# A change to a kernel

A Trainium2 kernel in Tile. Each change is traced through the code before it is run; then its result is given, and at the end why.

## The inputs

From the reference program:

~~~python
kernel_name = 'mk_macaron_d4_jaxref_r8_8adc66'
~~~

The reference program's inputs, by name, type and shape:

~~~text
L0_attn_x: float32 [4, 512, 128]
L0_attn_w_qkv: float32 [384, 128]
L0_attn_w_out: float32 [128, 128]
L0_attn_rel_emb: float32 [129, 8]
L0_ffn_input_patterns: float32 [1024, 128]
L0_ffn_process_input_weights: float32 [512, 1024]
L0_ffn_process_values: float32 [512, 64]
L0_ffn_output_input_weights: float32 [1024, 64]
L0_ffn_output_patterns: float32 [1024, 128]
L1_attn_Wq: float32 [128, 128]
L1_attn_Wk: float32 [128, 128]
L1_attn_Wv: float32 [128, 128]
L1_attn_Wo: float32 [128, 128]
L1_attn_Wb: float32 [128, 16]
L1_attn_bb: float32 [16]
L1_ffn_in_proj_w: float32 [384, 128]
L1_ffn_in_proj_b: float32 [384]
L1_ffn_out_proj_w: float32 [128, 128]
L1_ffn_out_proj_b: float32 [128]
L1_ffn_gate_w: float32 [8, 128]
L1_ffn_gate_b: float32 [8]
L1_ffn_expert_w: float32 [8, 128, 128]
L1_ffn_expert_b: float32 [8, 128]
L1_ffn_ln1_w: float32 [128]
L1_ffn_ln1_b: float32 [128]
L1_ffn_ln2_w: float32 [128]
L1_ffn_ln2_b: float32 [128]
L2_attn_Wqkv: float32 [384, 128]
L2_attn_Wout: float32 [128, 128]
L2_ffn_router_w: float32 [128, 8]
L2_ffn_router_b: float32 [8]
L2_ffn_w1: float32 [8, 128, 1024]
L2_ffn_b1: float32 [8, 1024]
L2_ffn_w2: float32 [8, 512, 128]
L2_ffn_b2: float32 [8, 128]
L3_attn_Wq: float32 [128, 128]
L3_attn_bq: float32 [128]
L3_attn_Wk: float32 [128, 128]
L3_attn_bk: float32 [128]
L3_attn_Wv: float32 [128, 128]
L3_attn_bv: float32 [128]
L3_attn_Wo: float32 [128, 128]
L3_attn_bo: float32 [128]
L3_ffn_wqkv: float32 [2, 128, 1536]
L3_ffn_q_scale: float32 [2, 64]
L3_ffn_k_scale: float32 [2, 64]
L3_ffn_wo: float32 [2, 512, 128]
L3_ffn_ln_g: float32 [2, 128]
L3_ffn_ln_b: float32 [2, 128]
L3_ffn_w1: float32 [2, 128, 682]
L3_ffn_b1: float32 [2, 682]
L3_ffn_w2: float32 [2, 341, 128]
L3_ffn_b2: float32 [2, 128]
~~~

## The kernel

This version passes the check below. Parts that the changes do not touch are left out, as marked.

~~~python
import math
from collections import deque
from contextlib import contextmanager
import numpy as np
import concourse.bass as bass
import concourse.tile as tile
from concourse import mybir
from concourse._compat import with_exitstack
from concourse.bass import ts
from concourse.masks import make_identity
F32, I32 = mybir.dt.float32, mybir.dt.int32
AF = mybir.ActivationFunctionType
ALU = mybir.AluOpType
AX = mybir.AxisListType
P = 128
B, S, D, H, HD = 4, 512, 128, 16, 8
NT = B * S // P
TB = S // P
# ... lines 19 to 21 left out
SC8 = 1.0 / math.sqrt(HD)
HID = int(D * 4 * 2 / 3)
HCH = [(0, 128), (128, 128), (256, HID - 256)]
KI, KP, KO = 128, 64, 128
# ... lines 26 to 28 left out
        self.at, self.n = {}, 0
# ... lines 30 to 51 left out
WS = Columns([
    ("1a_w", 400), ("1a_wo", 128),
    ("1f_wq", 128), ("1f_wk", 128), ("1f_wv", 128), ("1f_wo", 128), ("1f_bq", 1), ("1f_bk", 1),
    ("gate", 8), ("ew", 1024), ("eb", 128),
    ("2a_q", 128), ("2a_qs", 128), ("2a_k", 128), ("2a_ks", 128), ("2a_v", 128), ("2a_o", 128),
    ("2f_rw", 8),
# ... lines 58 to 78 left out
def tile_macaron(ctx, tc, x_in, const_in, vec_in, w0_in, ws_in, ws3_in, w2f_in, w3_in, out):
# ... lines 80 to 89 left out
    def bank(tag, name):
        n = 2 if tag in "kqd" else 1
        return psum["pool"].tile([P, n * 512], F32, tag=tag, name=name, bufs=psum["bufs"][tag])
# ... lines 93 to 109 left out
    def const(name):
        return CONST(cst, name)
    CT, ST, causal, kmask, kmax = const("CT"), const("ST"), const("causal"), const("kmask"), const("kmax")
    y = keep.tile([P, NT, D], F32, name="y")
    yT = keep.tile([P, B, S], F32, name="yT")
    yTf = yT.rearrange("p b s -> p (b s)")
    last_evac = [0]
    def evac(dst, src):
        last_evac[0] ^= 1
        if last_evac[0]:
            nc.scalar.copy(dst, src)
        else:
            nc.vector.tensor_copy(dst, src)
    def mm(dst, lhsT, rhs, start=True, stop=True):
        nc.tensor.matmul(dst, lhsT=lhsT, rhs=rhs, start=start, stop=stop)
    def transpose(dst, src):
        return nc.tensor.transpose(dst, src, ident[: src.shape[0], : src.shape[0]])
    def mm_in_order(dst, lhsT, rhs, start=True, stop=True):
        tc.keep_in_program_order(nc.tensor.matmul(dst, lhsT=lhsT, rhs=rhs, start=start, stop=stop))
    def transpose_in_order(dst, src):
        tc.keep_in_program_order(transpose(dst, src))
    def bcast(ap, n):
        return ap[:, :, None].to_broadcast([ap.shape[0], ap.shape[1], n])
    def rows(ap, n):
        return ap[:, None, :].to_broadcast([ap.shape[0], n, ap.shape[1]])
    def inverse_root(sb, dst, src, name, op, c, eng=None):
# ... lines 136 to 141 left out
        for i in range(3):
            to = dst if i == 2 else yy
# ... lines 144 to 171 left out
    def statistics(src, b, eng=None):
        st = keep.tile([P, TB, 6], F32, tag="ln_st", name="ln_st", bufs=2)
        mv = keep.tile([P, TB, 2], F32, tag="ln_mv", name="ln_mv", bufs=3)
        r = keep.tile([P, TB], F32, tag="ln_r", name="ln_r", bufs=3)
        for t in range(TB):
            nc.vector.bn_stats(st[:, t, :], src[:, b * TB + t, :])
            nc.vector.bn_aggr(mv[:, t, :], st[:, t, :])
        inverse_root(keep, r, mv[:, :, 1], "ir4", ALU.add, 1e-5, eng or nc.gpsimd)
        return mv, r
    def scaled(dst, src, b, stats):
        mv, r = stats
        for t in range(b * TB, b * TB + TB):
            i = t - b * TB
            nc.vector.tensor_scalar(dst[:, t, :], src[:, t, :], mv[:, i, 0:1], r[:, i : i + 1], ALU.subtract, ALU.mult)
    def normalize(dst, src, b, eng=None):
        scaled(dst, src, b, statistics(src, b, eng))
    def turn(b):
        pt = bank("m", "pt_y")
        for t in range(TB):
            transpose_in_order(pt[:, ts(t, P)], y[:, b * TB + t, :])
        nc.scalar.copy(yT[:, b, :], pt)
    clock, chains = [0], []
    def chain(b):
        parts = deque()
        chains.append([b, clock[0], parts])
        return lambda gap, f, products=True: parts.append((gap, f, products))
# ... lines 198 to 202 left out
    def tick(busy=False):
        clock[0] += 1
        for c in list(chains):
            while c[2] and clock[0] >= c[1] + c[2][0][0] and not (busy and c[2][0][2]):
                busy |= c[2][0][2]
                run(c)
    def leave_normed(b, spare, gap, eng=None):
        st = []
        spare(1, lambda: st.append(statistics(x, b, eng)), False)
        def scale():
            scaled(y, x, b, st[0])
            ready.add(b)
        spare(gap, scale, False)
        spare(gap, lambda: turn(b))
# ... lines 217 to 221 left out
    def take(b):
        finish_chains(b)
        if b in ready:
            ready.discard(b)
            return True
        return False
# ... lines 228 to 231 left out
    def begin(sb):
        finish_chains()
        if ready:
            for b in range(B):
                begin_sequence(b)
        else:
            layernorm(sb, y, x)
            to_yT()
    def project_out(sb, o, rec, wo):
        ao = sb.tile([P, D], F32, tag="ao", name="ao", bufs=2)
        if rec is None:
            nc.vector.tensor_copy(ao, o)
        else:
            nc.vector.tensor_mul(
                ao.rearrange("p (h d) -> p h d", d=HD), o.rearrange("p (h d) -> p h d", d=HD), bcast(rec, HD)
            )
        pt = bank("t", "pt_o")
        transpose(pt[:, :D], ao)
        aoT = sb.tile([P, P], F32, tag="aoT", name="aoT", bufs=2)
        nc.scalar.copy(aoT, pt[:, :D])
        po = bank("m", "po")
        mm(po[:, :D], aoT, wo)
        return po[:, :D]
    def softmax_heads(sb, s, n):
        m = s.shape[1]
        mx = sb.tile([P, m], F32, tag="sm_mx", name="sm_mx")
        nc.vector.tensor_reduce(mx, s, AX.X, ALU.max)
        nc.vector.tensor_sub(s, s, bcast(mx, n))
        nc.scalar.activation(s, s, AF.Exp, scale=SC8)
        sm = sb.tile([P, m], F32, tag="sm_sm", name="sm_sm", bufs=2)
        nc.vector.tensor_reduce(sm, s, AX.X, ALU.add)
        nc.vector.reciprocal(sm, sm)
        return sm
# ... lines 265 to 282 left out
    def l0_ffn(tag):
        with pool(tag) as sb:
# ... lines 285 to 293 left out
            def top(vals, n, k, name):
                w = sb.tile([B, n], F32, tag=f"w{n}", name=f"w_{name}")
                first = None
                for i in range(k // 8):
# ... lines 298 to 300 left out
                    first = m8 if first is None else first
# ... lines 302 to 319 left out
            w, _ = top(ra, 1024, KI, "in")
# ... lines 321 to 327 left out
            w, first = top(pa, 512, KP, "proc")
# ... lines 329 to 338 left out
            pv = W0(w0, "pv").rearrange("p (c n) -> p c n", n=64)
# ... lines 340 to 345 left out
            for half in range(2):
                po = bank("m", "po0")
                mm(po[:B, :], agg, oiw[:64, ts(half, 512)])
                nc.scalar.activation(oa[:, ts(half, 512)], po[:B, :], AF.Gelu)
            w, _ = top(oa, 1024, KO, "out")
            oT = columns(masked(w, oa, 1024, "osel"), 8, "oT")
            po = bank("m", "po1")
            op = W0(w0, "op").rearrange("p (c n) -> p c n", n=D)
            for c in range(8):
                mm(po[:B, :D], oT[:, c, :], op[:, c, :], c == 0, c == 7)
            o4 = sb.tile([B, D], F32, name="o4")
            nc.vector.tensor_copy(o4, po[:B, :D])
            pb = bank("m", "pb")
            selb = const("selb")
            for b in range(B):
                mm(pb[:, ts(b, D)], selb[:B, ts(b, P)], o4)
            for b in range(B):
                xb = x[:, ts(b, TB), :]
                nc.vector.scalar_tensor_tensor(xb, rows(pb[:, ts(b, D)], TB), 0.5, xb, ALU.mult, ALU.add)
    def l0_attn():
        with pool("l0a") as sb:
            begin(sb)
# ... lines 368 to 370 left out
            for b in range(B):
                pq = bank("m", "pq")
                mm(pq, wqkv[:, 0:128], yT[:, b, :])
                qT = sb.tile([P, S], F32, tag="qT", name="qT", bufs=2)
                nc.scalar.copy(qT, pq)
                skew = dram.tile([1, 16 + S * 512], F32, tag="skew", name="skew", bufs=2)
                nc.scalar.dma_start(skew[:, 0:16], zero)
                for t in range(TB):
                    pe = bank("m", "pe")
                    mm(pe, qT[:, ts(t, P)], E)
                    qe = sb.tile([P, 512], F32, tag="qe", name="qe", bufs=2)
                    evac(qe, pe)
                    at = 16 + t * P * 512
                    nc.sync.dma_start(skew[0, at : at + P * 512].rearrange("(p n) -> p n", p=P), qe)
                rel = sb.tile([P, TB, 544], F32, tag="rel", name="rel")
                flat = skew[0, 0:1]
                for c in range(4):
                    src = bass.AP(flat.tensor, flat.offset + 15 + c * 32 * 512, [[511, 32], [P * 512, TB], [1, 544]])
                    nc.sync.dma_start(rel[32 * c : 32 * c + 32, :, :], src)
                pk = bank("m", "pk")
                mm(pk, wqkv[:, 128:256], yT[:, b, :])
                km = sb.tile([P, 4, 32 + S], F32, tag="km", name="km")
                nc.gpsimd.memset(km[:, :, 0:32], 0.0)
                for j in range(4):
                    if j % 2:
                        nc.scalar.activation(km[:, j, 32:], pk, AF.Copy, scale=kmask[:, j : j + 1])
                    else:
                        nc.vector.tensor_scalar_mul(km[:, j, 32:], pk, kmask[:, j : j + 1])
                v2 = sb.tile([P, 16, D], F32, tag="v2", name="v2")
                for n4 in range(4):
                    pv = bank("t", "pv")
                    for i in range(4):
                        n = n4 * 4 + i
                        for half in range(2):
                            if n == 0:
                                for lo in range(2):
                                    a = 64 * half + 32 * lo
                                    mm(pv[a : a + 32, ts(i, D)], yT[:, b, 0:32], wqkv[:, 256:384])
                            else:
                                a = 64 * half
                                mm(pv[a : a + 64, ts(i, D)], yT[:, b, 32 * n - 32 : 32 * n + 32], wqkv[:, 256:384])
                    nc.vector.tensor_mul(
                        v2[:, ts(n4, 4), :], pv.rearrange("p (n d) -> p n d", d=D), rows(const("pm2"), 4)
                    )
                for pair in range(TB // 2):
                    relm = sb.tile([P, 2, 1024], F32, tag="relm", name="relm")
                    sall = sb.tile([P, 2, 1024], F32, tag="s", name="s")
                    for t2 in range(2):
                        t = pair * 2 + t2
                        r0 = rel[:, t, 0:1]
                        over = bass.AP(r0.tensor, r0.offset, [list(r0.ap[0]), [32, H], [1, 64]])
                        mask = const("m0f") if t == 0 else const("m0")
                        nc.gpsimd.tensor_add(relm[:, t2, :].rearrange("p (h k) -> p h k", k=64), over, rows(mask, H))
                    for g in range(4):
                        pg = bank("s", "pg0")
                        for t2 in range(2):
                            for c in range(4):
                                n = (pair * 2 + t2) * 4 + c
                                mm(
                                    pg[32 * c : 32 * c + 32, ts(t2, 256)].rearrange("p (j k) -> p j k", k=64),
                                    qT[32 * g : 32 * g + 32, ts(n, 32)],
                                    km[32 * g : 32 * g + 32, :, 32 * n : 32 * n + 64],
                                )
                        nc.vector.tensor_add(
                            sall[:, :, ts(g, 256)], pg.rearrange("p (t n) -> p t n", t=2), relm[:, :, ts(g, 256)]
                        )
                    rec = softmax_heads(sb, sall.rearrange("p t (h k) -> p (t h) k", k=64), 64)
                    for t2 in range(2):
                        t = pair * 2 + t2
                        PT = sb.tile([P, 8, P], F32, tag="PT", name="PT")
                        for q4 in range(2):
                            pt = bank("t", "pt0")
                            for i in range(4):
                                transpose(pt[:, ts(i, P)], sall[:, t2, ts(q4 * 4 + i, P)])
                            evac(PT[:, ts(q4, 4), :].rearrange("p a b -> p (a b)"), pt)
                        po = bank("m", "po_l0")
                        for hp in range(8):
                            for c in range(4):
                                mm(
                                    po[32 * c : 32 * c + 32, ts(hp, 16)],
                                    PT[:, hp, ts(c, 32)],
                                    v2[:, t * 4 + c, ts(hp, 16)],
                                )
# ... lines 454 to 468 stand in the diff
    def marked_keys(sb, src, bias):
        km = sb.tile([P, 4, S], F32, tag="km", name="km", bufs=2)
        for j in range(4):
            mj, bj = kmask[:, j : j + 1], bias[:, j : j + 1]
            if j % 2:
                nc.scalar.activation(km[:, j, :], src, AF.Identity, scale=mj, bias=bj)
            else:
                nc.vector.tensor_scalar(km[:, j, :], src, mj, bj, ALU.mult, ALU.add)
        return km
    def attention_tiles(sb):
        vh, nm = [], []
        for i in range(2):
            v = sb.tile([P, TB, H * VW + 32 - VW], F32, tag=f"vh{i}", name=f"vh{i}")
            nc.gpsimd.memset(v, 1.0)
            vh.append(v)
            n = sb.tile([P, TB, P], F32, tag=f"nm{i}", name=f"nm{i}")
            nc.gpsimd.memset(n, 0.0)
            nm.append(n)
        return vh, nm
    def values(vh, b, wv, bias):
        pv = bank("m", "pv")
        for t in range(TB):
            mm_in_order(pv[:, ts(t, D)], yT[:, b, ts(t, P)], wv)
        b3 = bass.AP(bias.tensor, bias.offset, [list(bias.ap[0]), [0, TB], [HD, H], [1, HD]])
        nc.vector.tensor_add(
            vh[:, :, : H * VW].rearrange("p t (h c) -> p t h c", c=VW)[:, :, :, :HD],
            pv.rearrange("p (t h d) -> p t h d", h=H, d=HD), b3,
        )
    def dense_attention(sb, prepare, finish, wo, masked):
        vhs, nms = attention_tiles(sb)
        seqs, units = {}, [(b, j) for b in range(B) for j in range(4)]
        n_steps = TB * len(units)
        qxs, PTs, pos, later = {}, {}, {}, {}
        order = [0, 3, 2, 1]
        def seq(b):
            if b not in seqs:
                seqs[b] = {"vh": vhs[b % 2], "ao": sb.tile([P, TB, D], F32, tag="ao", name="ao", bufs=2)}
            return seqs[b]
        def maxima(step, half):
            (b, j), qt = units[step // TB], order[step % TB]
            qT, km = seqs[b]["q"], seqs[b]["k"]
            nk = (qt + 1) * P if masked else S
            pq = bank("q", "pq_at")
            for i in range(2):
                g = half * 2 + i
                mm_in_order(
                    pq[:, i * 512 : i * 512 + nk],
                    qT[32 * g : 32 * g + 32, ts(qt, P)], km[32 * g : 32 * g + 32, j, :nk],
                )
            nm = nms[j % 2]
            if not masked:
                a = nm[:, qt, 0:1]
                to = bass.AP(a.tensor, a.offset + 64 * half + HD * (j ^ 1), [list(a.ap[0]), [32, 2]])
                nc.vector.tensor_reduce(to, pq.rearrange("p (i n) -> p i n", i=2), AX.X, ALU.max)
                return
            for i in range(2):
                at = 64 * half + 32 * i + HD * (j ^ 1)
                s = sb.tile([P, S], F32, tag="s", name="s")
                nc.vector.tensor_tensor_reduce(
                    s[:, :nk], pq[:, i * 512 : i * 512 + nk], causal[:, S - nk :], 1.0, -BIG, ALU.add, ALU.max,
                    nm[:, qt, at : at + 1],
# ... lines 530 to 538 left out
        def scores(step, half):
            u, kt = step // TB, step % TB
            b, j = units[u]
            q0 = kt * P if masked else 0
            pk = bank("k", "pk_at").rearrange("p (i n) -> p i n", i=2)
            for i in range(2):
                g = half * 2 + i
                mm_in_order(
                    pk[:, i, q0:], seqs[b]["k"][32 * g : 32 * g + 32, j, ts(kt, P)], qxs[u][32 * g : 32 * g + 32, q0:]
                )
            return pk
        def weights(step, half, pk):
            q0 = step % TB * P if masked else 0
            PT = sb.tile([P, 2, S], F32, tag="PT", name="PT", bufs=4)
            nc.scalar.activation(PT[:, :, q0:], pk[:, :, q0:], AF.Exp, scale=SC8)
            if masked:
                d = PT[:, :, q0 : q0 + P]
# ... lines 556 to 558 left out
            PTs[step, half] = PT
        def with_values(step, half):
            u, kt = step // TB, step % TB
            b, j = units[u]
            q0 = kt * P if masked else 0
            if kt == 0 and half == 0:
                pos[u] = bank("o", "po_at")
            PT = PTs.pop((step, half))
            for i in range(2):
                g = half * 2 + i
                at = (4 * g + j) * VW
                mm_in_order(
                    pos[u][32 * g : 32 * g + 32, q0:], seqs[b]["vh"][:, kt, at : at + 32], PT[:, i, q0:],
                    kt == 0, kt == TB - 1,
                )
        def end(u):
            b, j = units[u]
            ao, oT = seqs[b]["ao"], oTs.pop(u)
# ... lines 577 to 580 left out
            rec = sb.tile([P, 16], F32, tag="rec", name="rec", bufs=2)
# ... lines 582 to 585 left out
        def output(b):
            pt = bank("m", "pt_ao")
            for t in range(TB):
                transpose_in_order(pt[:, ts(t, P)], seqs[b]["ao"][:, t, :])
            aoT = sb.tile([P, S], F32, tag="oT", name="aoT")
            nc.scalar.copy(aoT, pt)
            seqs[b]["aoT"] = aoT
        def project(b):
            po = bank("m", "po_ao")
# ... lines 595 to 630 left out
    def l1_ffn(tag, xb):
        with pool(tag) as sb, banks(tag + "ps", **MIX):
# ... lines 633 to 635 left out
            def prepare(b, vh, seq):
# ... lines 637 to 640 left out
                def scale():
                    if not seq["ready"]:
                        scaled(y, x, b, seq.pop("stats"))
                def features():
                    if not seq["ready"]:
                        turn(b)
                def rotate():
# ... lines 648 to 650 left out
                    t2 = sb.tile([P, S], F32, tag="s", name="t2")
# ... lines 652 to 659 left out
                def keys():
                    pk = bank("m", "pk1")
                    mm_in_order(pk, WS(ws, "1f_wk"), seq["in"])
                    kT = sb.tile([P, S], F32, tag="kT", name="kT")
                    nc.scalar.copy(kT, pk)
                    seq["k"] = marked_keys(sb, kT, bkm)
# ... lines 666 to 675 left out
    def l1_experts(sb, b):
        yb, xb = y[:, ts(b, TB), :], x[:, ts(b, TB), :]
# ... lines 678 to 741 left out
    def l1_attn():
        with pool("l1a") as sb, banks("l1aps", d=2, m=3, o=1):
            w, wo = WS(ws, "1a_w"), WS(ws, "1a_wo")
            vms = []
            for i in range(2):
                vms.append(sb.tile([P, TB, 4, D], F32, name=f"vm{i}"))
                nc.gpsimd.memset(vms[i], 0.0)
            seqs, steps = {}, {}
# ... lines 750 to 764 left out
            def scale(b):
                qkv, vm = seqs[b]["qkv"], vms[b % 2]
                rn = sb.tile([P, TB * 32], F32, tag="rn", name="rn")
                nc.vector.tensor_reduce(rn, seqs[b].pop("sq").rearrange("p t (h d) -> p (t h) d", d=HD), AX.X, ALU.add)
                inverse_root(sb, rn, rn, "ir128", ALU.max, 1e-24)
                beta = sb.tile([P, TB, H], F32, tag="beta", name="beta")
                nc.vector.tensor_add(beta, qkv[:, :, 384:400], rows(VEC(vec, "1a_bb"), TB))
                nc.scalar.activation(beta, beta, AF.Sigmoid)
                qk = qkv[:, :, 0:256].rearrange("p t (h d) -> p t h d", d=HD)
                r4 = rn.rearrange("p (t h) -> p t h", t=TB)[:, :, :, None].to_broadcast([P, TB, 32, HD])
                nc.vector.tensor_mul(qk, qk, r4)
                for t in range(TB):
                    a = vm[:, t, 0, 0:1]
                    to = bass.AP(a.tensor, a.offset, [list(a.ap[0]), [32, 4], [D + HD, 4], [1, HD]])
                    nc.vector.tensor_mul(
                        to, qkv[:, t, 256:384].rearrange("p (g j d) -> p g j d", g=4, j=4),
                        beta[:, t, :].rearrange("p (g j) -> p g j", g=4)[:, :, :, None].to_broadcast([P, 4, 4, HD]),
                    )
# ... lines 783 to 793 left out
            def scores(n):
                qkT, qm = steps[n]["qkT"], steps[n].pop("qm")
                PT = sb.tile([P, H, P], F32, tag="PT", name="PT", bufs=2)
                for half in range(2):
                    pss = bank("d", "ps_1a")
                    for i in range(2):
                        g = 2 * half + i
                        mm_in_order(
                            pss[:, ts(i, 512)], qkT[32 * g : 32 * g + 32, 1, :],
                            qm[32 * g : 32 * g + 32].rearrange("p j l -> p (j l)"),
                        )
                    to = PT[:, ts(half, 8), :]
                    if half:
                        nc.scalar.copy(to.rearrange("p h l -> p (h l)"), pss)
                        nc.gpsimd.affine_select(
                            to, to, pattern=[[0, 8], [1, P]], base=0, channel_multiplier=-1, compare_op=ALU.is_ge, fill=0.0
                        )
                    else:
                        nc.vector.tensor_mul(to, pss.rearrange("p (h l) -> p h l", l=P), rows(const("m1"), 8))
                steps[n]["PT"] = PT
            def with_values(n):
                b, t = n // TB, n % TB
                vm, st = vms[b % 2], steps[n]
                po = bank("m", "po_1a")
# ... lines 818 to 838 left out
            def output(n):
                b, t = n // TB, n % TB
                pz = bank("m", "pz_1a")
                mm_in_order(pz[:, :D], steps.pop(n)["oT"], wo)
                xt = x[:, b * TB + t, :]
                nc.vector.tensor_add(xt, pz[:, :D], xt)
                if t == TB - 1:
                    leave_normed(b, chain(b), 4)
                    del seqs[b]
# ... lines 848 to 853 left out
    def l2_ffn(tag):
        with pool(tag) as sb, banks(tag + "ps", d=2, t=2, m=2):
            begin(sb)
            yd = dram.tile([P * NT, D], F32, tag="yd", name="yd")
            od = dram.tile([P * NT + P, D], F32, tag="od", name="od")
            nc.sync.dma_start(yd.rearrange("(p t) d -> p t d", t=NT), y)
            g = sb.tile([P, NT, 8], F32, name="g")
            pl = bank("m", "pl2")
            for t in range(NT):
                mm(pl[:, ts(t, 8)], yTf[:, ts(t, P)], WS(ws, "2f_rw"))
            nc.vector.tensor_add(g, pl[:, : NT * 8].rearrange("p (t e) -> p t e", e=8), rows(VEC(vec, "2f_rb"), NT))
            softmax8(sb, g)
            oh = first_max(sb, g, "oh")
            cum = [sb.tile([P, NT, 8], F32, name=f"cum{i}") for i in range(2)]
            src = oh
            for i in range(4):
                n, dst = 1 << i, cum[i % 2]
                nc.vector.tensor_copy(dst[:, :n, :], src[:, :n, :])
                nc.vector.tensor_add(dst[:, n:, :], src[:, n:, :], src[:, : NT - n, :])
                src = dst
            before = sb.tile([P, NT, 8], F32, name="before")
            nc.vector.tensor_sub(before, src, oh)
            pos = bank("m", "pos")
            flat = lambda v: v.rearrange("p t e -> p (t e)")
            mm(pos[:, 128:136], ones, src[:, NT - 1, :])
            mm(pos[:, 0:128], ones, flat(before), True, False)
            mm(pos[:, 0:128], const("m1"), flat(oh), False, True)
# ... lines 881 to 886 left out
            nc.vector.tensor_mul(tri, rows(nf, 8), const("lower8").rearrange("p (e i) -> p e i", i=8))
            nc.vector.tensor_reduce(base, tri, AX.X, ALU.add)
            nc.vector.tensor_add(end, base, nf)
            past = sb.tile([P, SLOTS, 8], F32, name="past")
            nc.vector.tensor_tensor(past, bcast(const("iota")[:, :SLOTS], 8), rows(end, SLOTS), ALU.is_ge)
            es = sb.tile([P, SLOTS], F32, name="es")
            nc.vector.tensor_reduce(es, past, AX.X, ALU.add)
            ei = sb.tile([P, SLOTS], I32, name="ei")
            nc.vector.tensor_scalar_min(ei, es, 7.0)
            to = sb.tile([P, NT, 8], F32, name="to")
            nc.vector.scalar_tensor_tensor(to, rows(base, NT), float(P), pos[:, 0:128].rearrange("p (t e) -> p t e", e=8), ALU.mult, ALU.add)
            nc.vector.tensor_mul(to, to, oh)
            di, qi = sb.tile([P, NT], I32, name="di"), sb.tile([P, NT], I32, name="qi")
            df, slot, place = (sb.tile([P, NT], F32, name=n) for n in ("df", "slot", "place"))
            nc.vector.tensor_reduce(df, to, AX.X, ALU.add)
# ... lines 902 to 905 left out
            nc.vector.tensor_copy(place, di)
            in_place = sb.tile([P, NT, P], F32, name="in_place")
            in_slot = sb.tile([P, NT, SLOTS], F32, name="in_slot")
            nc.vector.tensor_tensor(in_slot, rows(const("iota")[:, :SLOTS], NT), bcast(slot, SLOTS), ALU.is_equal)
            nc.vector.tensor_mul(in_slot, in_slot, bcast(const("row1"), SLOTS))
            pi = bank("m", "pi")
            for t in range(NT):
                nc.vector.tensor_scalar(in_place[:, t, :], const("iota"), place[:, t : t + 1], None, ALU.is_equal)
                mm(pi[:, :SLOTS], in_place[:, t, :], in_slot[:, t, :], t == 0, t == NT - 1)
# ... lines 915 to 917 left out
            nc.vector.tensor_scalar(none, pi[:, :SLOTS], 0.0, const("spare"), ALU.is_equal, ALU.mult)
            nc.vector.scalar_tensor_tensor(go, pi[:, :SLOTS], -1.0, none, ALU.add, ALU.add)
            w, xT, hT, out_rows = {}, {}, {}, {}
            def load(s):
                e = nc.values_load(ei[0:1, s : s + 1], engines=[mybir.EngineType.SP], min_val=0, max_val=7)
                w[s] = sb.tile([P, W2F.n], F32, tag="w", name="w", bufs=5)
                nc.sync.dma_start(w[s], w2f_in[bass.ds(e, 1), :, :].rearrange("e p n -> (e p) n"))
            def fetch(s):
                xg = sb.tile([P, D], F32, tag="xg", name="xg", bufs=4)
                nc.gpsimd.indirect_dma_start(xg, None, yd[:, :], bass.IndirectOffsetOnAxis(ap=come[:, s : s + 1], axis=0))
                xT[s] = xg
            def to_features(s):
                pt = bank("t", "pt_x")
                transpose_in_order(pt[:, :P], xT[s])
                xT[s] = sb.tile([P, P], F32, tag="xT", name="xT", bufs=3)
                nc.scalar.copy(xT[s], pt[:, :P])
            def hidden(s):
                p = bank("d", "pag2")
                w1, b1 = W2F(w[s], "w1"), W2F(w[s], "b1")
                for c in (4, 5, 6, 7, 0, 1, 2, 3):
                    mm_in_order(p[:, ts(c, P)], w1[:, ts(c, P)], xT[s])
                hT[s] = sb.tile([P, 4, P], F32, tag="hT", name="hT", bufs=3)
                for c in range(4):
                    sg = sb.tile([P, P], F32, tag="sg", name="sg", bufs=4)
                    nc.scalar.activation(sg, p[:, ts(4 + c, P)], AF.Sigmoid, bias=b1[:, 4 + c : 5 + c])
                    nc.vector.scalar_tensor_tensor(hT[s][:, c, :], p[:, ts(c, P)], b1[:, c : c + 1], sg, ALU.add, ALU.mult)
                del xT[s]
            def result(s):
                po = bank("m", "po2")
                w2 = W2F(w[s], "w2")
                for c in range(4):
                    mm_in_order(po[:, :D], hT[s][:, c, :], w2[:, ts(c, D)], c == 0, c == 3)
                o = sb.tile([P, D], F32, tag="o", name="o", bufs=4)
                nc.vector.tensor_add(o, po[:, :D], W2F(w[s], "b2"))
                out_rows[s] = o
                del w[s], hT[s]
            def send(s):
                nc.gpsimd.indirect_dma_start(od[:, :], bass.IndirectOffsetOnAxis(ap=go[:, s : s + 1], axis=0), out_rows.pop(s), None)
            for n in range(-5, SLOTS + 2):
                for part, lag in ((load, -5), (fetch, -4), (to_features, -1), (hidden, 0), (result, 1), (send, 1)):
                    if 0 <= n - lag < SLOTS:
                        part(n - lag)
            oall = sb.tile([P, NT, D], F32, name="oall")
# ... lines 961 to 1023 stand in the diff
                def prepare(b, vh, seq):
                    def first(n):
                        p1 = bank("m", "p1")
                        mm_in_order(p1, WS3(ws3, f"3a_{n}"), yT[:, b, :])
                        seq[n] = sb.tile([P, S], F32, tag=f"t{n}", name="t1", bufs=2)
                        nc.vector.scalar_tensor_tensor(seq[n], p1, WS3(ws3, f"3a_b{n}"), CT, ALU.add, ALU.mult)
                    def second(n):
                        p2 = bank("m", "p2")
                        mm_in_order(p2, WS3(ws3, f"3a_{n}s"), yT[:, b, :])
                        t2 = sb.tile([P, S], F32, tag="t2", name="t2", bufs=2)
                        nc.vector.scalar_tensor_tensor(t2, p2, WS3(ws3, f"3a_b{n}s"), ST, ALU.add, ALU.mult)
                        nc.gpsimd.tensor_add(seq[n], seq[n], t2)
                        if n == "k":
                            seq["k"] = marked_keys(sb, seq["k"], kmax)
                    return (
                        (-14, lambda: begin_sequence(b)), (-13.5, lambda: first("k")), (-12, lambda: second("k")),
                        (-10.5, lambda: first("q")), (-9, lambda: second("q")),
                        (-7.5 if b else -4, lambda: values(vh, b, WS3(ws3, "3a_v"), VEC(vec, "3a_bv"))),
                    )
                def finish(b, pr):
                    xb = x[:, ts(b, TB), :]
                    nc.vector.tensor_add(xb, pr, xb)
                    nc.gpsimd.tensor_add(xb, xb, rows(VEC(vec, "3a_bo"), TB))
                    leave_normed(b, chain(b), 4)
                dense_attention(sb, prepare, finish, WS3(ws3, "3a_o"), False)
    def l3_ffn(w3, tag, first):
        with pool(tag) as sb, banks(tag + "ps", d=3, m=2):
            units = [(l, b) for l in range(2) for b in range(B)]
            n_steps = TB * len(units)
            u_state = {}
            s_state = {}
            def W(l, name):
                return W3(w3, f"{name}{l}")
            def tmp(name):
                return sb.tile([P, S], F32, tag="tmp", name=name, bufs=4)
            def act(*args, **kw):
                tc.keep_in_program_order(nc.scalar.activation(*args, **kw))
            def act_copy(dst, src):
                tc.keep_in_program_order(nc.scalar.copy(dst, src))
            def pair(name):
                return bank("d", name)
            def shift(dst, src):
                act_copy(dst[0:64], src[0:64])
                nc.gpsimd.memset(dst[64:128, 0:1], 0.0)
                nc.vector.tensor_copy(dst[64:128, 1:S], src[64:128, 0 : S - 1])
            def norm_unit(u):
                l, b = units[u]
                u_state[u] = {"ready": l or take(b)}
                if not u_state[u]["ready"]:
                    normalize(y, x, b)
            def open_unit(u):
                l, b = units[u]
                if not u_state[u]["ready"]:
                    turn(b)
                hT = sb.tile([P, S], F32, tag="hT", name="hT", bufs=2)
                shift(hT, yT[:, b, :])
# ... lines 1080 to 1082 left out
            def project(step):
# ... lines 1084 to 1087 left out
                mm_in_order(p[:, 0:512], h, W(l, "wq"))
                mm_in_order(p[:, 512:1024], h, W(l, "wk"))
                pv = bank("m", "pv3")
                mm_in_order(pv, h, W(l, "wv"))
# ... lines 1092 to 1094 left out
                t1 = sb.tile([P, 16, 64], F32, tag="t1", name="t1", bufs=3)
                t2 = sb.tile([P, 16, 64], F32, tag="t2", name="t2")
# ... lines 1097 to 1099 left out
                nc.vector.tensor_mul(by_head(t1), by_head(p3), over(tab[:, 0]))
                for half in range(2):
                    a, z = ts(half, 32), ts(1 - half, 32)
                    nc.vector.tensor_mul(by_head(t2[:, :, a]), by_head(p3[:, :, z]), over(tab[:, 1, :, a]))
                rn = sb.tile([P, 16], F32, tag="rn", name="rn", bufs=4)
                nc.vector.tensor_reduce(rn, sq, AX.X, ALU.add)
                nc.gpsimd.tensor_add(t1, t1, t2)
                inverse_root(sb, rn, rn, "ir16", ALU.max, 1e-24, nc.gpsimd)
                nc.gpsimd.tensor_mul(t1, t1, bcast(rn, 64))
                v = sb.tile([P, S], F32, tag="v", name="v", bufs=7)
                act_copy(v, pv)
# ... lines 1111 to 1116 left out
                s_state[step] = {"qk": t1, "v": v, "vb": vb}
            def to_features(step):
                u, t = step // TB, step % TB
                qk = s_state[step].pop("qk")
                pt = pair("pt_qk")
                for i in range(2):
                    for fc in range(4):
                        transpose_in_order(
                            pt[:, ts(4 * i + fc, P)], qk[:, 8 * i + 2 * fc : 8 * i + 2 * fc + 2, :].rearrange("p h d -> p (h d)")
                        )
                qT = sb.tile([P, 4, P], F32, tag="qT", name="qT", bufs=3)
# ... lines 1128 to 1133 left out
            def weights(step):
                u, t = step // TB, step % TB
                qT, kT = s_state[step].pop("qT"), u_state[u]["kT"]
                ps = pair("ps3")
                for fc in range(4):
                    for w in range(2):
                        for r in range(2):
                            at = r * 512 + fc * P
# ... lines 1142 to 1147 left out
                mask = const("m3") if t else const("m3f")
# ... lines 1149 to 1152 left out
            def exponentials(step):
                s, nm = s_state[step]["s"], s_state[step].pop("nm")
                sm = sb.tile([P, 8], F32, tag="sm", name="sm", bufs=2)
                for i in range(8):
                    si = s[:, i, :]
                    act(si, si, AF.Exp, bias=nm[:, i : i + 1], accum_out=sm[:, i : i + 1])
                nc.vector.reciprocal(sm, sm)
                nc.gpsimd.tensor_mul(s, s, bcast(sm, P))
            def turn_weights(step):
                s = s_state[step].pop("s")
                pt = pair("pt3")
                for i in range(8):
                    transpose_in_order(pt[:, ts(i, P)], s[:, i, :])
                PT = sb.tile([P, 8, P], F32, tag="PT", name="PT", bufs=2)
                act_copy(PT.rearrange("p h n -> p (h n)"), pt)
                s_state[step]["PT"] = PT
            def with_values(step):
                u, t = step // TB, step % TB
                st = s_state[step]
                PT = st["PT"]
                po = bank("m", "po3")
                for fc in range(4):
                    for w, v in enumerate((st["vb"], st["v"])):
                        for r in range(2):
                            h = 2 * fc + r
                            mm_in_order(
                                po[64 * r : 64 * r + 64, fc * P + w * 64 : fc * P + w * 64 + 64],
                                v[:, ts(h, 64)], PT[:, r * 4 + fc, ts(w, 64)],
                            )
                if t == 0:
                    u_state[u]["oT"] = sb.tile([P, 4, S], F32, tag="oT", name="oT")
                nc.vector.tensor_copy(u_state[u]["oT"][:, :, ts(t, P)], po.rearrange("p (c n) -> p c n", n=P))
                s_state.pop(step - 1, None)
# ... lines 1186 to 1204 left out
            def variance(u):
                sq = u_state[u].pop("sq")
                pv = bank("m", "pvar")
# ... lines 1208 to 1224 left out
            def hidden(u, c):
                l, b = units[u]
                at, n = HCH[c]
# ... lines 1228 to 1248 left out
            def leave(b):
# ... lines 1250 to 1252 left out
                xb = x[:, ts(b, TB), :].rearrange("p t d -> p (t d)")
# ... lines 1254 to 1262 left out
            parts = [
# ... lines 1264 to 1283 left out
    with pool("ws") as wp:
        ws = wp.tile([P, WS.n], F32, name="ws")
# ... lines 1286 to 1337 left out
def _rotary_tables():
# ... lines 1339 to 1346 left out
    scale = base[None, :] ** power[:, None]
    scale = np.concatenate([scale, scale], -1)
# ... lines 1349 to 1354 left out
def _layouts(d):
    p1 = np.arange(D) ^ 1
# ... lines 1357 to 1369 left out
    ws = {
        "1a_w": np.concatenate([d["L1_attn_Wq"], d["L1_attn_Wk"], d["L1_attn_Wv"], d["L1_attn_Wb"]], 1),
        "1a_wo": d["L1_attn_Wo"],
        "1f_wq": ipw[0:128].T, "1f_wk": ipw[128:256].T, "1f_wv": ipw[256:384].T, "1f_wo": d["L1_ffn_out_proj_w"].T,
        "1f_bq": col(ipb[0:128]), "1f_bk": col(ipb[128:256]),
        "gate": d["L1_ffn_gate_w"].T, "ew": d["L1_ffn_expert_w"].transpose(2, 0, 1), "eb": d["L1_ffn_expert_b"],
# ... lines 1376 to 1400 left out
        parts = {
            "wq": q, "wk": k, "tab": tab, "wv": qkv[:, 1024:1536],
            "wo": _chunks(d["L3_ffn_wo"][l]), "w1": d["L3_ffn_w1"][l], "w2": _chunks(w2p),
            "lg": col(d["L3_ffn_ln_g"][l]), "lb": col(d["L3_ffn_ln_b"][l]),
            "b1a": b1p[0].reshape(3, P).T, "b1g": b1p[1].reshape(3, P).T, "b2": col(d["L3_ffn_b2"][l]),
        }
# ... lines 1407 to 1419 left out
def kernel(**inputs):
# ... lines 1421 to 1424 left out
    args = [
        nc.dram_tensor(n, a.shape, mybir.dt.from_np(a.dtype), kind="ExternalInput").ap() for n, a in arrays.items()
    ]
    args.append(nc.dram_tensor("out_0_dram", (P, NT, D), F32, kind="ExternalOutput").ap())
# ... lines 1429 to 1433 left out
~~~

## The check

Each version is built for the chip and then run in the instruction-level simulator with its race detector on. The run must end, and the outputs must be finite and agree with the reference within bounds. A version can fail by a data race, a semaphore race, a deadlock, NaN or inf, wrong values, a read of memory that it has not written, or a refusal by the build. The simulator fills memory that was never written with NaN and refuses most reads of bytes that still belong to an earlier tile. Tile gives a tile its slot at its first write; tiles of one tag take their slots in the order in which the code first writes them, while other ready work may be reordered; a deadlock over slots is found when the kernel is built.

## Change 1, to the kernel above

~~~diff
--- before.py
+++ after.py
@@ -454,15 +454,6 @@
                         pr = project_out(sb, po[:, :D], rec[:, ts(t2, H)], wo)
                         xt = x[:, b * TB + t, :]
                         nc.vector.tensor_add(xt, pr, xt)
-    def masked_keys(sb, src):
-        km = sb.tile([P, 4, S], F32, tag="km", name="km", bufs=2)
-        for j in range(4):
-            mj = kmask[:, j : j + 1]
-            if j % 2:
-                nc.scalar.activation(km[:, j, :], src, AF.Identity, scale=mj)
-            else:
-                nc.vector.tensor_scalar_mul(km[:, j, :], src, mj)
-        return km
     LEAD = 5
     VW = HD + 1
     MIX = dict(k=1, q=2, o=1, m=1)
@@ -961,63 +952,143 @@
             nc.sync.dma_start(oall, od[: P * NT, :].rearrange("(p t) d -> p t d", t=NT))
             nc.vector.scalar_tensor_tensor(x, oall, 0.5, x, ALU.mult, ALU.add)
     def l2_attn():
+        pin = tc.keep_in_program_order
         with pool("l2a") as sb:
-            begin(sb)
-            for b in range(B):
-                qk = []
-                for n in "qk":
-                    p1, p2 = bank("s", "p1"), bank("s", "p2")
-                    mm(p1, WS(ws, f"2a_{n}"), yT[:, b, :])
-                    mm(p2, WS(ws, f"2a_{n}s"), yT[:, b, :])
-                    t1 = sb.tile([P, S], F32, tag=f"t{n}", name="t1", bufs=2)
-                    t2 = sb.tile([P, S], F32, tag="t2", name="t2")
-                    nc.vector.tensor_mul(t1, p1, CT)
-                    nc.vector.tensor_mul(t2, p2, ST)
-                    nc.gpsimd.tensor_add(t1, t1, t2)
-                    qk.append(t1)
-                qT = qk[0]
-                km = masked_keys(sb, qk[1])
-                v4 = sb.tile([P, 16, D], F32, tag="v4", name="v4")
-                for n4 in range(4):
-                    pv = bank("t", "pv2")
-                    for i in range(4):
-                        n = n4 * 4 + i
-                        for r in range(4):
-                            mm(pv[32 * r : 32 * r + 32, ts(i, D)], yT[:, b, ts(n, 32)], WS(ws, "2a_v"))
-                    nc.vector.tensor_mul(
-                        v4[:, ts(n4, 4), :], pv.rearrange("p (n d) -> p n d", d=D), rows(const("pm4"), 4)
-                    )
-                s = sb.tile([P, TB, 512], F32, tag="s", name="s")
+            v4s = []
+            for i in range(2):
+                v4s.append(sb.tile([P, 16, 4, 4 * VW], F32, name=f"v4{i}"))
+                nc.gpsimd.memset(v4s[i], 0.0)
+                for r in range(4):
+                    nc.gpsimd.memset(v4s[i][32 * r : 32 * r + 32, :, :, VW * r + HD : VW * r + VW], 1.0)
+            stats, four, qk, kms, steps, ao, aoT = {}, {}, {}, {}, {}, {}, {}
+            def stat(b):
+                stats[b] = None if take(b) else statistics(x, b, None if b else nc.vector)
+            def scale(b):
+                if stats[b]:
+                    scaled(y, x, b, stats[b])
+            def features(b):
+                if stats[b]:
+                    turn(b)
+            def repeated(b):
+                four[b] = sb.tile([P, 16, 4, 32], F32, tag="four", name="four")
+                a = yT[:, b, 0:1]
+                pin(nc.scalar.copy(four[b], bass.AP(a.tensor, a.offset, [list(a.ap[0]), [32, 16], [0, 4], [1, 32]])))
+            def first(b, n):
+                p1 = bank("m", "p1")
+                mm_in_order(p1, WS(ws, f"2a_{n}"), yT[:, b, :])
+                qk[b, n] = sb.tile([P, S], F32, tag=f"t{n}", name="t1", bufs=2)
+                pin(nc.vector.tensor_mul(qk[b, n], p1, CT))
+            def second(b, n):
+                p2 = bank("m", "p2")
+                mm_in_order(p2, WS(ws, f"2a_{n}s"), yT[:, b, :])
+                t2 = sb.tile([P, S], F32, tag="t2", name="t2", bufs=2)
+                pin(nc.vector.tensor_mul(t2, p2, ST))
+                nc.gpsimd.tensor_add(qk[b, n], qk[b, n], t2)
+            def keys(b, js):
+                if b not in kms:
+                    kms[b] = sb.tile([P, 4, S], F32, tag="km", name="km", bufs=2)
+                for j in js:
+                    to, mj = kms[b][:, j, :], kmask[:, j : j + 1]
+                    if j % 2:
+                        pin(nc.scalar.activation(to, qk[b, "k"], AF.Identity, scale=mj))
+                    else:
+                        pin(nc.vector.tensor_scalar_mul(to, qk[b, "k"], mj))
+            def values(b, n4):
+                pv = bank("m", "pv2")
+                for i in range(4):
+                    mm_in_order(pv[:, ts(i, D)], four[b][:, n4 * 4 + i, :, :].rearrange("p r k -> p (r k)"), WS(ws, "2a_v"))
+                to = v4s[b % 2][:, ts(n4, 4), :, :].rearrange("p n g c -> p (n g) c")
+                src = pv.rearrange("p (n r d) -> p n r d", r=4, d=HD)
+                if n4 % 2:
+                    for r in range(4):
+                        at = slice(32 * r, 32 * r + 32)
+                        pin(nc.scalar.copy(to[at, :, VW * r : VW * r + HD], src[at, :, r, :]))
+                else:
+                    a = const("pm4")
+                    mask = bass.AP(a.tensor, a.offset, [list(a.ap[0]), [0, 16], [HD, 4], [1, HD]])
+                    pin(nc.vector.tensor_mul(to.rearrange("p n (r c) -> p n r c", c=VW)[:, :, :, :HD], src, mask))
+            def scores(n):
+                if n % 2:
+                    return
+                b = n // TB
+                pss = [bank("s", "ps_2a") for _ in range(4)]
+                for t2 in range(2):
+                    for c in range(4):
+                        for g in range(4):
+                            k = 32 * ((n % TB + t2) * 4 + c)
+                            mm_in_order(
+                                pss[g][32 * c : 32 * c + 32, ts(t2, P)].rearrange("p (j k) -> p j k", k=32),
+                                qk[b, "q"][32 * g : 32 * g + 32, k : k + 32], kms[b][32 * g : 32 * g + 32, :, k : k + 32],
+                            )
+                s = sb.tile([P, 2, H, 32], F32, tag="s", name="s", bufs=3)
                 for g in range(4):
-                    pss = bank("s", "ps_2a")
-                    for t in range(TB):
-                        for c in range(4):
-                            n = t * 4 + c
-                            mm(
-                                pss[32 * c : 32 * c + 32, ts(t, P)].rearrange("p (j k) -> p j k", k=32),
-                                qT[32 * g : 32 * g + 32, ts(n, 32)],
-                                km[32 * g : 32 * g + 32, :, ts(n, 32)],
-                            )
-                    for t in range(TB):
-                        nc.vector.tensor_add(
-                            s[:, t, ts(g, P)].rearrange("p (j k) -> p j k", k=32),
-                            pss[:, ts(t, P)].rearrange("p (j k) -> p j k", k=32),
-                            rows(const("m2"), 4),
+                    for t2 in range(2):
+                        pin(nc.vector.tensor_add(
+                            s[:, t2, ts(g, 4), :], pss[g][:, ts(t2, P)].rearrange("p (j k) -> p j k", k=32), rows(const("m2"), 4)
+                        ))
+                mx = sb.tile([P, 2 * H], F32, tag="mx", name="mx", bufs=2)
+                s3 = s.rearrange("p t h k -> p (t h) k")
+                pin(nc.vector.tensor_reduce(mx, s3, AX.X, ALU.max))
+                nc.gpsimd.tensor_sub(s3, s3, bcast(mx, 32))
+                steps[n], steps[n + 1] = s, s
+            def exponentials(n):
+                if n % 2 == 0:
+                    pin(nc.scalar.activation(steps[n], steps[n], AF.Exp, scale=SC8))
+            def turn_weights(n):
+                s = steps[n][:, n % 2, :, :].rearrange("p h k -> p (h k)")
+                pt = bank("t", "pt_2a")
+                for g in range(4):
+                    transpose_in_order(pt[:, ts(g, P)], s[:, ts(g, P)])
+                PT = sb.tile([P, 4, P], F32, tag="PT", name="PT", bufs=2)
+                pin(nc.scalar.copy(PT.rearrange("p a b -> p (a b)"), pt))
+                steps[n] = PT
+            def with_values(n):
+                b, t = n // TB, n % TB
+                PT = steps.pop(n)
+                po = bank("m", "po_2a")
+                for g in range(4):
+                    for c in range(4):
+                        mm_in_order(
+                            po[32 * c : 32 * c + 32, ts(g, 4 * VW)], PT[:, g, ts(c, 32)], v4s[b % 2][:, t * 4 + c, g, :]
                         )
-                rec = softmax_heads(sb, s.rearrange("p t (h k) -> p (t h) k", k=32), 32)
+                o = po[:, : H * VW].rearrange("p (h c) -> p h c", c=VW)
+                rec = sb.tile([P, H], F32, tag="rec", name="rec", bufs=2)
+                pin(nc.vector.reciprocal(rec, o[:, :, HD]))
+                if t == 0:
+                    ao[b] = sb.tile([P, TB, D], F32, tag="ao", name="ao", bufs=2)
+                pin(nc.vector.tensor_mul(ao[b][:, t, :].rearrange("p (h d) -> p h d", d=HD), o[:, :, :HD], bcast(rec, HD)))
+            def turn_sums(b):
+                pt = bank("m", "pt_o")
                 for t in range(TB):
-                    pt = bank("t", "pt_2a")
-                    for g in range(4):
-                        transpose(pt[:, ts(g, P)], s[:, t, ts(g, P)])
-                    PT = sb.tile([P, 4, P], F32, tag="PT", name="PT", bufs=2)
-                    evac(PT.rearrange("p a b -> p (a b)"), pt)
-                    po = bank("m", "po_2a")
-                    for g in range(4):
-                        for c in range(4):
-                            mm(po[32 * c : 32 * c + 32, ts(g, 32)], PT[:, g, ts(c, 32)], v4[:, t * 4 + c, ts(g, 32)])
-                    pr = project_out(sb, po[:, :D], rec[:, ts(t, H)], WS(ws, "2a_o"))
-                    xt = x[:, b * TB + t, :]
-                    nc.vector.tensor_add(xt, pr, xt)
+                    transpose_in_order(pt[:, ts(t, P)], ao[b][:, t, :])
+                aoT[b] = sb.tile([P, S], F32, tag="aoT", name="aoT", bufs=2)
+                pin(nc.scalar.copy(aoT[b], pt))
+            def output(b):
+                po = bank("m", "po")
+                for t in range(TB):
+                    mm_in_order(po[:, ts(t, D)], aoT[b][:, ts(t, P)], WS(ws, "2a_o"))
+                xb = x[:, ts(b, TB), :].rearrange("p t d -> p (t d)")
+                pin(nc.vector.tensor_add(xb, po, xb))
+                leave_normed(b, chain(b), 4)
+            parts = [
+                (stat, -9, 3), (scale, -8, 3), (features, -7, 3), (repeated, -6, 3),
+                (lambda b: first(b, "k"), -6, 4), (lambda b: second(b, "k"), -5, 3),
+                (lambda b: first(b, "q"), -5, 4), (lambda b: second(b, "q"), -4, 3),
+                (lambda b: keys(b, (0, 1)), -4, 4), (lambda b: keys(b, (2, 3)), -3, 3),
+                (lambda b: values(b, 0), -3, 4), (lambda b: values(b, 1), -2, 3), (lambda b: values(b, 2), -1, 3),
+                (lambda b: values(b, 3), 0, 3), (turn_sums, 7, 3), (output, 7, 4),
+            ]
+            stages = ((scores, 0), (exponentials, 1), (turn_weights, 2), (None, 0), (with_values, 3))
+            for n in range(-9, NT + 4):
+                for place, (part, lag) in enumerate(stages):
+                    if part and 0 <= n - lag < NT:
+                        part(n - lag)
+                    for f, at, when in parts:
+                        b, rest = divmod(n - at, TB)
+                        if place == when and not rest and 0 <= b < B:
+                            f(b)
+                    if n >= 0 or place == 0:
+                        tick()
     def l3_attn():
         with pool("l3a") as sb:
             with banks("l3apa", **MIX):
~~~

### Trace

**Step 1. Hunks.**
- Hunk 1 removes `masked_keys`, whose only printed caller was the old `l2_attn`.
- Hunk 2 rewrites `l2_attn` as a software pipeline. New SBUF tiles are `v4s` (two of [128,16,4,36]), `four` [128,16,4,32] with no `bufs`, `t2` with 2, `s` with 3, `mx` 2, `PT` 2, `rec` 2, `ao` 2 and `aoT` 2.
- PSUM: four "s" banks are held together, plus "t" for `pt_2a` and "m" for the rest.
- Most ACT and DVE instructions now go through `pin = tc.keep_in_program_order`. Matmuls and transposes go through the `_in_order` helpers.

**Step 2. Values layout.** `four[b]` repeats each 32-token block four times, so `lhsT` is [128,128] and `pv` row 32r+k holds token 32n+k. `to` is [128,16,36]. For odd `n4`, the ACT copies write partitions 32r..32r+31, columns 9r..9r+7. For even `n4`, the masked multiply writes 8 of every 9 columns and leaves column 9r+8 alone. The GpSimd memsets set that column to 1.0 only in partition block r, starting at partitions 0, 32, 64 and 96. `with_values` takes K=128 (j,k) against 36 columns. Column 9r+8 receives the sum of head r's weights, and `reciprocal(rec, o[:, :, HD])` reads it. Four groups give 144 columns, inside one bank. Every byte of `v4s` is written before a read. The arithmetic holds.

**Step 3. Are `v4s` halves reused too early?** `values(b, 0)` runs at n=4b-3, while `with_values(4(b-2))` runs at n=4b-5. `values(b, 1)` at 4b-2 follows the t=1 reader at 4b-4. `values(b, 2)` at 4b-1 and `values(b, 3)` at 4b follow the last reader at 4b-2. The first reader in the new sequence is at 4b+3. No overwrite in the code's order.

**Step 4. Scores.** `scores(n)` runs for even n and writes four "s" banks interleaved before any add reads them, so it needs four "s" slots at once. The default bank counts are in left-out lines; no finding rests on them. `s` has 3 slots. Pair n is created at n, and its last transposes are at n+3. Pairs at n and n+2 overlap, so 3 suffices. The GpSimd subtract reads SBUF only, which is legal. `PT` is written at n+2 and read at n+3 with 2 slots, which closes it.

**Step 5. Lifetime of `four`.** The tile call is `four[b] = sb.tile([P, 16, 4, 32], F32, tag="four", name="four")`, with no `bufs`. The pool default stands in left-out lines. The printed tiles bear on it: `qT`, `ao`, `aoT`, `km` and `PT` ask for `bufs=2` explicitly, which would be redundant with a default of 2. Tiles meant to be paired are otherwise given separate names (`vh0`, `vh1`). One slot is the consistent reading.

The schedule from `parts` is:
- `(repeated, -6, 3)`: n = -6, -2, 2, 6 for b = 0, 1, 2, 3.
- `values(b, 0)`, `(b, 1)`, `(b, 2)`, `(b, 3)`: n = 4b-3, 4b-2, 4b-1, 4b.

So `repeated(b+1)` at n=4b-2 comes ahead of `values(b, 1)`, `values(b, 2)` and `values(b, 3)`, which still read `four[b]`. Can the single slot be freed in time?

**Step 6. First trip, b=0.** `repeated(1)` at n=-2 waits on ACT until the matmuls of `values(0, 3)` at n=0 have read `four[0]`. The PE instructions between are `values(0, 1)`, `first(1,"k")`, `second(1,"k")`, `values(0, 2)`, `first(1,"q")`, `scores(0)` and `second(1,"q")`. Their inputs come from `yT`, `four[0]`, `qk` and `kms[0]`. The ACT parts of those (the last are `features(1)` at -3 and `keys(0, (2, 3))` at -3) precede `repeated(1)`. The evacuations between are on DVE, except that of `values(0, 1)`, which holds one "m" bank. With a second "m" bank the PE gets through. This trip can finish with only a stall.

**Step 7. Second trip, b=1.** `repeated(2)` is at n=2, place 3. Its write is `pin(nc.scalar.copy(four[b], ...))`. With one slot it needs every reader of `four[1]` finished, including the matmuls of `values(1, 3)` at n=4, place 3.

Later ACT work in program order: n=3, place 1 gives `exponentials(2)`, `pin(nc.scalar.activation(steps[n], steps[n], AF.Exp, scale=SC8))`. It is pinned and sits behind `repeated(2)`.

PE work before `values(1, 3)`: n=4, place 2 gives `turn_weights(2)`, whose `transpose_in_order(pt[:, ts(g, P)], s[:, ts(g, P)])` reads the tile that `exponentials(2)` rewrites. These transposes are pinned ahead of `mm_in_order(pv[:, ts(i, D)], four[b]...)` of `values(1, 3)`, since place 2 comes before place 3.

The loop is:
- `repeated(2)` on ACT waits for the slot of `four[1]`.
- The slot waits for `values(1, 3)` on PE.
- `values(1, 3)` is behind `turn_weights(2)` on PE.
- `turn_weights(2)` waits for `exponentials(2)` on ACT.
- `exponentials(2)` is behind `repeated(2)`.

**Step 8. Can reordering open it?** Every member is pinned: ACT copy and activation by `pin`, transposes and matmuls by the in-order helpers. The slot rule also fixes first-write order of the tag. Nothing in the loop is ready work that is free to move. More PSUM banks would not alter it.

**Step 9. Third trip, b=2.** `repeated(3)` at n=6 waits on `values(2, 3)` at n=8. At n=7 `turn_sums(0)` ends in a pinned ACT copy to `aoT`, and `output(0)` has in-order matmuls that read it, ahead of n=8. A second loop of the same shape exists, so the first is no miscount of one place.

**Step 10. Other places.** `ao` is created at n=4b+3 and read at 4b+7, with 2 slots. `ao[b+1]` begins at 4b+7 and fits. `kms` has 2 slots: sequence b+1 starts at 4b, and b-1's last scores are at 4b-2. `t{n}` has 2 slots: `first(b+1,"k")` at 4b-2, place 4 replaces b-1's tile, whose key readers are over; for q, b-1's last scores at 4b-2 precede 4b-1. These close.

**Step 11. Weighing.** The layout, masks and remaining slot counts hold. The fault is the lifetime of `four`: with one slot, a closed wait between ACT and PE arises at n=2..4 on every schedule that respects the pins. It should surface when the kernel is built, before any value is computed. The residual doubt is the unprinted pool default, which the explicit `bufs=2` elsewhere makes unlikely to exceed one. The forecast is a deadlock.

Verdict before the run: it deadlocks (chance of passing: 17 in 100).

### Result

The version deadlocked.

~~~text
DeadlockException: Deadlock detected!
Tile four_11791 (needed by I-11792, InstTensorCopy from kernel.py::975) is waiting for a slot of tag 'four' (without tag= or offset=, a tile's tag is its name) of pool 'l2a' (bufs=1); all of that tag's slots are held by four_11596.
If the tiles on a line above must be live at the same time, raise bufs= for their tag or give some of them another tag.
  line 1500, in kernel: with tile.TileContext(nc) as tc:
~~~

## Trying a fix

Steps 5 to 7 found this: tag 'four' of pool 'l2a' has bufs=1, and four_11791 waits, likely in `repeated(2)`, for four_11596. A repair must put `repeated(b)` after `values(b - 1, 3)`; offset -3 does so and, unlike a second slot, takes no SBUF.

~~~diff
--- before.py
+++ after.py
@@ -1072,5 +1072,5 @@
                 leave_normed(b, chain(b), 4)
             parts = [
-                (stat, -9, 3), (scale, -8, 3), (features, -7, 3), (repeated, -6, 3),
+                (stat, -9, 3), (scale, -8, 3), (features, -7, 3), (repeated, -3, 3),
                 (lambda b: first(b, "k"), -6, 4), (lambda b: second(b, "k"), -5, 3),
                 (lambda b: first(b, "q"), -5, 4), (lambda b: second(b, "q"), -4, 3),
~~~

`repeated(b)` now runs at n=4b-3, place 3. The last reader of the previous tile, `values(b - 1, 3)`, is at n=4b-4, place 3, and the first new reader, `values(b, 0)`, follows at 4b-3, place 4. Every slot wait therefore points backwards in program order. SBUF and PSUM counts stay the same. The remaining risk is a second fault behind the first, such as bank counts or helpers in left-out lines. A pass is likely. Chance of passing: 88 in 100.

The patched version passed the check.

The pass confirms that the single slot of `four` suffices once the copy moves; it does not show which trip stuck, and the patched version was not run on a chip. The cause's "A repair must put" is too strong: a second slot would also order the lifetimes, though its room was not run. The patch cures the fault; the copy gives up its place in program order ahead of the previous sequence's last three `values`, where with one slot it could not run.

## Why change 1 failed

The message gives the tag `four` one slot, and a tag with one slot takes a new tile only after the old one's last use. The old `l2_attn` had no `four`: its value matmuls read `yT` directly, and they and their evacuations came in one pass over b, without pinned order.

On a chip. The build stops while the instructions are being ordered, so no program exists and nothing reaches a chip.

The trace in hindsight. The forecast was right. Steps 5 and 7 decided it: step 5 set `repeated(b+1)` ahead of three readers of `four[b]`, and step 7 traced the pinned loop. Step 5's one slot was an inference from explicit `bufs=2` elsewhere, with the pool default left out; the message settles it. Step 6's stall without deadlock rests on "With a second "m" bank", a count not printed, so step 4's "no finding rests on them" is false of the bank counts; the message does not say which trip stuck. Step 9's second loop at b=2 was not run on its own; the patched version removes it too, since `repeated(3)` moves to n=9, place 3, after `values(2, 3)` at n=8.

To carry over. When a loop becomes a software pipeline with pinned order, give each tile's first write and last use a position (n, place), and check that under a tag with k slots the first write of the tile k later falls after that last use. If it does not, follow the pinned instructions and the data waits between them on every engine involved for a loop.
